# A change to a kernel

A Trainium2 kernel in raw Bass. Each change is traced through the code before it is run; then its result is given, and at the end why.

## The inputs

From the reference program:

~~~python
kernel_name = 'mk_cond_resid_d2_seqx_r4_7d1b5f'
~~~

The reference program's inputs, by name, type and shape:

~~~text
x: float32 [32, 256, 256]
fside_BxSxS_0: float32 [32, 256, 256]
itok_B_0_5: int32 [32]
condB_tauraws: float32 [32]
cond_256: float32 [32, 64]
condB_bn2: float32 [32]
cond_1024: float32 [32, 256]
L0_cond_braak_embed: float32 [6, 256]
L1_cond_tau_ctx: float32 []
L1_cond_Wg: float32 [256, 512]
L1_cond_bg: float32 [256]
L1_cond_Wn1: float32 [64, 256]
L1_cond_bn1: float32 [64]
L1_cond_Wsoma: float32 [256, 256]
L1_cond_bsoma: float32 [256]
L1_cond_Wtemp: float32 [256, 256]
L1_cond_btemp: float32 [256]
L1_cond_Wout: float32 [256, 256]
L1_cond_gamma: float32 [256]
L1_cond_beta: float32 [256]
~~~

## The kernel

This version passes the check below. Parts that the changes do not touch are left out, as marked.

~~~python
from contextlib import ExitStack
import concourse.bass as bass
from concourse import mybir
F32 = mybir.dt.float32
F32R = mybir.dt.float32r
I32 = mybir.dt.int32
ALU = mybir.AluOpType
ACT = mybir.ActivationFunctionType
AX_X = mybir.AxisListType.X
P = 128
def build(nc, x_pos, f_pos, x_chn, f_chn, stage, tau, wn2T, bn2, blendT, embed, tau_ctx, wgT, bg, wn1T, bn1, wsT, bs,
          wtT, bt, woT, gamma, beta, out):
    PAIRS, _, NB, ST, D = x_pos.shape
    _, _, CT, _, S = x_chn.shape
    B = PAIRS * NB
# ... lines 16 to 18 left out
    CH = 16
    REP = P // NT
    KT = S // (REP * CH)
    N = NB * S
    CHN = N // CH
    EPS = 1e-5
    HC = CH // 2
    GROUPS = [(j,) for j in range(HC)] + [(j, j + 1) for j in range(HC, CH, 2)]
    NG = len(GROUPS)
    def width(j):
        return max((CH - j + 1) // 2 * 2, HC)
    NPROD = 4
    NADD = CH - 1
    FAR_AFTER = 9
    bias_d = nc.dram_tensor("bias_rows", (PAIRS, NB, S), F32, kind="Internal").ap()
    with ExitStack() as ctx:
        def sb(name, shape, dt=F32):
            return ctx.enter_context(nc.sbuf_tensor(name, shape, dt))
        def sem(name):
            return ctx.enter_context(nc.semaphore(name))
        ident = sb("ident", [P, P])
        zeros = sb("zeros", [P, S])
        WgT = sb("WgT", [P, 2 * CT, D])
        Wn1T = sb("Wn1T", [P, CT, P])
        Wn2T = sb("Wn2T", [P, REP, NT])
        WsT = sb("WsT", [P, CT, D])
        WtT = sb("WtT", [P, CT, D])
        WoT = sb("WoT", [P, CT, D])
        gammaB = sb("gammaB", [P, D])
        betaB = sb("betaB", [P, D])
        bgC = sb("bgC", [P, CT])
        bsC = sb("bsC", [P, CT])
        btC = sb("btC", [P, CT])
# ... lines 52 to 57 left out
        decayX = sb("decayX", [P, S])
# ... lines 59 to 63 left out
        wrep = sb("wrep", [P, D])
        powers = sb("powers", [P, S + 1])
        chunkend = sb("chunkend", [P, P])
        leave = sb("leave", [P, P // CH, NT])
        read = sb("read", [P, KT, S])
        near = sb("near", [P, CH, D], F32R)
# ... lines 70 to 72 left out
        rowF = sb("rowF", [NSTAGE, 1])
        hot = sb("hot", [NSTAGE, B])
        emb = sb("emb", [NSTAGE, S])
        biasR = sb("biasR", [B, S])
        Wgh, Wgl = sb("Wgh", [P, CT, D], F32R), sb("Wgl", [P, CT, D], F32R)
        Wn1h, Wn1l = sb("Wn1h", [P, CT, P], F32R), sb("Wn1l", [P, CT, P], F32R)
        Wsh, Wsl = sb("Wsh", [P, CT, D], F32R), sb("Wsl", [P, CT, D], F32R)
        negHalf = sb("negHalf", [P, NB * ST])
        xn = sb("xn", [P, NB, ST, D])
        kn = sb("kn", [P, NB, ST, D])
        xT = sb("xT", [P, CT, NB, S])
        kT = sb("kT", [P, CT, NB, S])
        bias = sb("bias", [P, NB, S])
        qT = sb("qT", [P, CT, NB, S])
        prob = sb("prob", [P, NB, ST, S])
        probT = sb("probT", [P, ST, NB, S])
        rowmax = sb("rowmax", [P, NB, ST])
        negmax = sb("negmax", [P, NB, ST])
        rowsum = sb("rowsum", [P, NB, ST])
        rowinv = sb("rowinv", [P, NB, ST])
        x2n = sb("x2n", [P, NB, ST, D])
        x2b = sb("x2b", [P, 2, NB, ST, D])
        x2T = sb("x2T", [P, CT, NB, S])
        x2h, x2l = sb("x2h", [P, CT, NB, S], F32R), sb("x2l", [P, CT, NB, S], F32R)
        cxT = sb("cxT", [P, CT, NB, S])
# ... lines 98 to 106 stand in the diff
        prod = sb("prod", [P, NPROD, CT, N])
        farT = sb("farT", [P, CT, N])
        acc = sb("acc", [P, 2, CT, N])
        soma = sb("soma", [P, 2, CT, N])
        thT = sb("thT", [P, CT, N])
        sgT = sb("sgT", [P, CT, N])
        stats = sb("stats", [P, NB * ST, 6])
        both = sb("both", [P, NB * ST, 2])
        dif = sb("dif", [P, NB * ST])
        dif2 = sb("dif2", [P, NB * ST])
        mean = sb("mean", [P, NB * ST])
        varE = sb("varE", [P, NB * ST])
        rstd = sb("rstd", [P, NB * ST])
        cen = sb("cen", [P, NB * ST, D])
        y = sb("y", [P, 2, NB, ST, D])
        wide = prod[:, :, :, :].rearrange("p i t n -> p (i t n)").rearrange("p (j d) -> p j d", d=D)
        assert NPROD * CT * N == CH * D and CH % NPROD == 0
        nearP = [ctx.enter_context(nc.psum_tensor(f"nearP{i}", [P, CT, N], F32)) for i in range(2)]
        work = [ctx.enter_context(nc.psum_tensor(f"work{i}", [P, 2, N], F32)) for i in range(2)]
        w_in = sem("w_in")
        bias_out = sem("bias_out")
        x_in = sem("x_in")
        k_in = sem("k_in")
        xT_in = sem("xT_in")
        kT_in = sem("kT_in")
# ... lines 132 to 138 left out
        c_hot, c_blmax, c_w4 = sem("c_hot"), sem("c_blmax"), sem("c_w4")
        c_biasrow = sem("c_biasrow")
        c_chunkend, c_leave, c_const = sem("c_chunkend"), sem("c_leave"), sem("c_const")
        c_dve = sem("c_dve")
        q_pool = sem("q_pool")
        score_ps = sem("score_ps")
        max_dv, negmax_dv = sem("max_dv"), sem("negmax_dv")
        prob_sb = sem("prob_sb")
        rowinv_dv = sem("rowinv_dv")
        pT_ps, pT_sb = sem("pT_ps"), sem("pT_sb")
        att_ps = sem("att_ps")
        x2_dv = sem("x2_dv")
        x2b_pool = sem("x2b_pool")
        x2T_ps, x2T_sb = sem("x2T_ps"), sem("x2T_sb")
        x2h_sb, x2l_dv = sem("x2h_sb"), sem("x2l_dv")
        cx_dv = sem("cx_dv")
        h1_ps, h1_sb = sem("h1_ps"), sem("h1_sb")
        g_ps, thG_sb, g_dv = sem("g_ps"), sem("thG_sb"), sem("g_dv")
        m_ps, thM_sb, ms_dv = sem("m_ps"), sem("thM_sb"), sem("ms_dv")
        mN_ps, mN_sb = sem("mN_ps"), sem("mN_sb")
        lv_pool = sem("lv_pool")
        gn_ps, gn_sb = sem("gn_ps"), sem("gn_sb")
        st_ps, Hw_dv = sem("st_ps"), sem("Hw_dv")
        far_ps, far_sb = sem("far_ps"), sem("far_sb")
        near_ps, near_dv, near_pool = sem("near_ps"), sem("near_dv"), sem("near_pool")
# ... lines 164 to 170 stand in the diff
        NLOAD = 13 + 2 * REP
        NLATE = 2 + REP
        NZERO = 7
        def need(eng, s, value):
            if not isinstance(value, int) or value > 0:
                eng.wait_ge(s, value)
        def steps(eng, body):
            def peeled(s):
                body(s, s + 2 < PAIRS, s + 1 < PAIRS, 0 <= s < PAIRS, s >= 1, (s + 1) % 2, (s + 1) // 2)
            peeled(-1)
            peeled(0)
            with eng.Fori(0, (PAIRS - 4) // 2) as i:
                body(i * 2 + 1, True, True, True, True, 0, i + 1)
                body(i * 2 + 2, True, True, True, True, 1, i + 1)
            for s in range(PAIRS - 3, PAIRS + 1):
                peeled(s)
        block = ctx.enter_context(nc.Block())
        @block.sync
        def _(sp):
            def load_xT(pair):
                sp.dma_start(xT[:, :, :, :], x_chn[pair]).then_inc(xT_in, 16)
            def load_bias(pair):
                sp.dma_start(bias[:, :, :], bias_d[pair].partition_broadcast(P)).then_inc(bias_in, 16)
            def load_kT(pair):
                sp.dma_start(kT[:, :, :, :], f_chn[pair]).then_inc(kT_in, 16)
# ... lines 196 to 201 left out
            loads = [
# ... lines 203 to 207 left out
                (WtT[:, :, :], wtT.rearrange("(t p) n -> p t n", p=P)),
                (WoT[:, :, :], woT.rearrange("(t p) n -> p t n", p=P)),
                (gammaB[:, :], gamma.partition_broadcast(P)), (betaB[:, :], beta.partition_broadcast(P)),
                (bgC[:, :], bg), (bsC[:, :], bs), (btC[:, :], bt),
            ]
            for dst, src in loads:
                sp.dma_start(dst, src).then_inc(w_in, 16)
# ... lines 215 to 229 left out
            def load_next(s):
# ... lines 231 to 237 left out
                need(sp, x2_dv, (s + 2) * 4)
                load_xn(s + 2)
            def store_last(s, par):
                need(sp, y_dv, s * 4)
# ... lines 242 to 254 left out
        def _(pool):
            pool.memset(ident[:, :], 0.0).then_inc(c_zero, 1)
# ... lines 257 to 260 left out
            pool.memset(read[:, :, :], 0.0).then_inc(c_zero, 1)
            pool.memset(negHalf[:, :], -0.5).then_inc(c_zero, 1)
            pool.wait_ge(c_zero, NZERO)
            pool.affine_select(out=ident[:, :], in_=ident[:, :], compare_op=ALU.not_equal, fill=1.0, base=0,
# ... lines 265 to 267 left out
            pool.affine_select(out=leave[:, :, :], in_=leave[:, :, :], compare_op=ALU.is_ge, fill=0.0, base=0,
                               pattern=[[-CH, P // CH], [0, NT]], channel_multiplier=1).then_inc(c_mask, 1)
            pool.wait_ge(c_mask, 1)
            pool.affine_select(out=leave[:, :, :], in_=leave[:, :, :], compare_op=ALU.is_ge, fill=0.0,
                               base=CH - 1, pattern=[[CH, P // CH], [0, NT]],
# ... lines 273 to 275 left out
            def queries(pair):
# ... lines 277 to 279 left out
                pool.tensor_tensor(qT[:, :, :, :], xT[:, :, :, :],
                                   bias[:, :, :].unsqueeze(1).to_broadcast([P, CT, NB, S]),
                                   ALU.add).then_inc(q_pool, 1)
            queries(0)
            def body(s, n, a, r, z, pa, h):
                pr = 1 - pa
                def add(j):
                    if not r:
                        return
                    need(pool, near_dv, s * CH + j + 1)
                    if j == FAR_AFTER + 1:
                        need(pool, far_pool, s + 1)
                    elif j > 1:
                        need(pool, near_pool, s * NADD + j - 1)
                    d = acc[:, pr].rearrange("p t (c k) -> p t c k", k=CH)[:, :, :, j:CH]
                    src = prod[:, j % NPROD, :, 0:CHN * (CH - j)].rearrange("p t (c k) -> p t c k", k=CH - j)
                    pool.tensor_tensor(d, d, src, ALU.add).then_inc(near_pool, 1)
                    if j == FAR_AFTER:
                        need(pool, far_sb, (s + 1) * 2)
                        need(pool, near_pool, s * NADD + j)
                        pool.tensor_tensor(acc[:, pr], acc[:, pr], farT[:, :, :], ALU.add)\
                            .then_inc(far_pool, 1)
                for j in range(1, 5):
                    add(j)
                if n:
                    queries(s + 2)
                for j in range(5, 8):
                    add(j)
                if z:
                    tail(s)
                for j in range(8, 10):
                    add(j)
                if a:
                    need(pool, x2_dv, (s + 2) * 4)
                    if z:
                        need(pool, y_dv, s * 4)
                    bb = betaB[:, :].unsqueeze(1).to_broadcast([P, NB * ST, D])
                    pool.tensor_tensor(x2b[:, pa].rearrange("p b t d -> p (b t) d"),
                                       x2n[:, :, :, :].rearrange("p b t d -> p (b t) d"), bb,
                                       ALU.add).then_inc(x2b_pool, 1)
                for j in range(10, 12):
                    add(j)
                if a:
                    need(pool, mN_sb, s + 2)
                    if r:
                        need(pool, st_ps, (s + 1) * 4)
                    each = [P, NB * ST, P // CH, NT]
                    pool.tensor_tensor(lv[:, :, :, :], mN[:, :, :].unsqueeze(2).to_broadcast(each),
                                       leave[:, :, :].unsqueeze(1).to_broadcast(each),
                                       ALU.mult).then_inc(lv_pool, 1)
                for j in range(12, CH):
                    add(j)
            def tail(s):
                need(pool, var_dv, s)
                pool.tensor_tensor(rstd[:, :], varE[:, :], negHalf[:, :], ALU.pow).then_inc(rstd_pool, 1)
            steps(pool, body)
        @block.scalar
        def _(act):
            act.wait_ge(w_in, 16 * NLOAD)
            act.activation(alphaC[:, :], tauC[:, :], ACT.Exp).then_inc(c_exp, 1)
            act.activation(alphaX[:, :], tauX[:, :], ACT.Exp).then_inc(c_exp, 1)
            act.wait_ge(c_blmax, 1)
            for t in range(CT):
                act.activation(blT[:, t, :], blT[:, t, :], ACT.Exp, bias=blM[:, t:t + 1],
                               accum_out=blS[:, t:t + 1]).then_inc(c_blexp, 1)
# ... lines 345 to 367 stand in the diff
                        need(act, pT_ps, (s + 1) * 2 + t + 1)
                        act.copy(probT[:, t].rearrange("p b s -> p (b s)"), work[0][:, t, :]).then_inc(pT_sb, 1)
                if r:
                    for t in range(CT):
                        need(act, far_ps, s * 2 + t + 1)
# ... lines 373 to 378 stand in the diff
                                       bias=bsC[:, t:t + 1]).then_inc(soma_sb, 1)
                if a:
                    for t in range(CT):
# ... lines 382 to 389 stand in the diff
                                       scale=0.5).then_inc(thG_sb, 1)
                    need(act, m_ps, s + 2)
                    act.activation(thM[:, :], work[0][:, 0, :], ACT.Tanh, bias=bn2C[:, 0:1],
                                   scale=0.5).then_inc(thM_sb, 1)
                    need(act, mN_ps, s + 2)
                    if r:
                        need(act, lv_pool, s + 1)
                    act.activation(mN[:, :, :], work[0][:, 1, :].rearrange("p (q n) -> p q n", n=P)[:, :, 0:NT],
                                   ACT.Copy, bias=2.0).then_inc(mN_sb, 1)
            steps(act, body)
        @block.tensor
        def _(pe):
            pe.wait_ge(c_ident, 1)
            pe.wait_ge(c_hot, 1)
            pe.matmul(work[0][0:B, 0, 0:S], hot[:, :], emb[:, :], start=True, stop=True).then_inc(c_bias_ps, 1)
            pe.wait_ge(c_w4, 1)
            for t in range(CT):
                ins = pe.transpose(work[1][:, 0, t * P:(t + 1) * P],
                                   w4[:, t].rearrange("p r n -> p (r n)"), ident[:, :])
            ins.then_inc(c_wrep_ps, 1)
            pe.wait_ge(c_chunkend, 1)
            pe.transpose(work[1][:, 1, 0:P], chunkend[:, :], ident[:, :]).then_inc(c_leave_ps, 1)
            pe.wait_ge(c_const, 1)
            def transposes(dst, src_of, done):
                for t in range(2):
# ... lines 415 to 422 stand in the diff
                    ins.then_inc(done, 1)
            def thrice(dst, lh, ll, rh, rl, first, last):
                pe.matmul(dst, lh, rh, start=first, stop=False)
                pe.matmul(dst, ll, rh, start=False, stop=False)
                return pe.matmul(dst, lh, rl, start=False, stop=last)
            def flat(v, k):
                return v[:, k].rearrange("p b s -> p (b s)")
            def body(s, n, a, r, z, pa, h):
                pr = 1 - pa
                def near_group(g):
                    if not r:
                        return
# ... lines 435 to 456 stand in the diff
                        ins = pe.matmul(dst[:, m // 2, (m % 2) * D:(m % 2 + 1) * D],
                                        lv[:, b * ST + st, off:off + REP, :].rearrange("p c n -> p (c n)"),
                                        gn[:, b, st, :], start=True, stop=True)
                        if m % 2:
# ... lines 461 to 470 stand in the diff
                                                qT[:, k, b, t * P:(t + 1) * P], kT[:, k, b, :],
                                                start=(k == 0), stop=(k == CT - 1))
                        ins.then_inc(score_ps, 1)
                if r:
                    need(pe, g_dv, (s + 1) * 2)
                    for b in range(NB):
# ... lines 477 to 508 stand in the diff
                    for b in range(NB):
                        for t in range(ST):
                            for k in range(ST):
                                ins = pe.matmul(work[0][:, b, t * D:(t + 1) * D],
# ... lines 513 to 562 stand in the diff
                        if e == 0:
                            need(pe, cx_dv, (s + 2) * 4)
                        for k in range(CT):
# ... lines 566 to 585 stand in the diff
            chain = [0]
            def link(ins):
                chain[0] += 1
                ins.then_inc(c_dve, 1)
                dve.wait_ge(c_dve, chain[0])
            dve.wait_ge(w_in, 16 * NLOAD)
            dve.wait_ge(c_row, 1)
            link(dve.tensor_copy(stF[:, :], stI[:, :]))
            link(dve.tensor_copy(rowF[:, :], rowI[:, :]))
            dve.tensor_scalar(hot[:, :], stF[:, :], rowF[:, 0:1], None, ALU.is_equal).then_inc(c_hot, 1)
            link(dve.tensor_reduce(blM[:, :], blT[:, :, :], AX_X, ALU.max))
            dve.tensor_scalar(blM[:, :], blM[:, :], -1.0, None, ALU.mult).then_inc(c_blmax, 1)
            dve.wait_ge(c_exp, 2)
            for a_ in (alphaC, alphaX):
                link(dve.tensor_scalar(a_[:, :], a_[:, :], 1.0, None, ALU.add))
                link(dve.reciprocal(a_[:, :], a_[:, :]))
            dve.wait_ge(c_zero, NZERO)
            dve.tensor_scalar(decayX[:, :], zeros[:, :], alphaX[:, 0:1], None, ALU.add)
            dve.memset(powers[:, 0:1], 1.0)
            link(dve.tensor_tensor_scan(powers[:, 1:S + 1], alphaC[:, 0:1].to_broadcast([P, S]), zeros[:, :],
                                        1.0, ALU.mult, ALU.add))
            ce = chunkend[:, :].rearrange("p (c k) -> p c k", k=CH)
            for k in range(CH):
                ins = dve.tensor_copy(ce[:, :, k], powers[:, CH - 1 - k:CH - k].to_broadcast([P, P // CH]))
            ins.then_inc(c_chunkend, 1)
            dve.wait_ge(c_blexp, CT)
            link(dve.reciprocal(blR[:, :], blS[:, :]))
            for t in range(CT):
                for r in range(REP):
                    ins = dve.tensor_scalar(w4[:, t, r, :], blT[:, t, :], blR[:, t:t + 1], 0.25,
                                            ALU.mult, ALU.mult)
            ins.then_inc(c_w4, 1)
            for c in range(S // CH - 1):
                kk, m, t0 = c % REP, c // REP, (c + 1) * CH
                dve.tensor_copy(read[kk * NT:(kk + 1) * NT, m, t0:S], powers[kk * NT:(kk + 1) * NT, 1:1 + S - t0])
            dve.wait_ge(c_bias_ps, 1)
            dve.tensor_copy(biasR[:, :], work[0][0:B, 0, 0:S]).then_inc(c_biasrow, 1)
            dve.wait_ge(c_wrep_ps, 1)
            link(dve.tensor_copy(wrep[:, :], work[1][:, 0, 0:D]))
            dve.wait_ge(c_leave_ps, 1)
            dve.tensor_copy(leave[:, :, :],
                            work[1][:, 1, 0:NT].unsqueeze(1).to_broadcast([P, P // CH, NT])).then_inc(c_leave, 1)
            for j in range(CH):
                ins = dve.tensor_scalar(wide[:, j, :], wrep[:, :], powers[:, j:j + 1], None, ALU.mult)
            link(ins)
            link(dve.tensor_copy(near[:, :, :], wide))
            for r in range(1, REP, 2):
                rows = slice(r * NT, (r + 1) * NT)
                dve.tensor_tensor(near[rows], wide[rows], near[rows].bitcast(F32), ALU.subtract)
            for v in (bgC, btC, bn2C):
                dve.tensor_scalar(v[:, :], v[:, :], 0.5, None, ALU.mult)
            link(dve.tensor_scalar(WoT[:, :, :], WoT[:, :, :], 0.5, None, ALU.mult))
            dve.wait_ge(w_late, 16 * NLATE)
            for w, hi, lo in ((WgT[:, 0:CT, :], Wgh, Wgl), (Wn1T[:, :, :], Wn1h, Wn1l), (WsT[:, :, :], Wsh, Wsl)):
                link(dve.tensor_copy(hi[:, :, :], w))
                ins = dve.tensor_tensor(lo[:, :, :], w, hi[:, :, :].bitcast(F32), ALU.subtract)
            ins.then_inc(c_const, 1)
            for par in range(2):
                dve.memset(y[:, par, 0, 0, 0:1], 0.0).then_inc(y_out[par], 16)
            def body(s, n, a, r, z, pa, h):
                def near_group(g):
                    if not r:
                        return
                    need(dve, near_ps, s * NG + g + 1)
                    at = 0
# ... lines 651 to 657 stand in the diff
                        else:
                            need(dve, near_pool, s * NADD + (j - NPROD if j >= NPROD else j - NPROD + 1))
# ... lines 660 to 678 stand in the diff
                        dve.tensor_reduce(rowmax[:, b, :], work[0][:, b, :].rearrange("p (t s) -> p t s", s=S),
                                          AX_X, ALU.max).then_inc(max_dv, 1)
# ... lines 681 to 706 stand in the diff
                    if r:
                        need(dve, x2b_pool, s + 1)
                    for b in range(NB):
                        need(dve, att_ps, (s + 1) * 2 + b + 1)
                        for t in range(ST):
                            dve.scalar_tensor_tensor(
# ... lines 713 to 719 stand in the diff
                        dve.tensor_tensor(x2l[:, k].rearrange("p b s -> p (b s)"), work[0][:, k, :],
                                          x2h[:, k].rearrange("p b s -> p (b s)").bitcast(F32),
                                          ALU.subtract).then_inc(x2l_dv, 1)
# ... lines 723 to 735 stand in the diff
                    dve.tensor_tensor(dif[:, :], stats[:, :, 1], stats[:, :, 4], ALU.subtract)\
                       .then_inc(both_dv, 1)
                    need(dve, both_dv, s * 2)
                    dve.tensor_scalar(mean[:, :], both[:, :, 0], 0.5, None, ALU.mult).then_inc(mean_dv, 1)
                    dve.tensor_tensor(dif2[:, :], dif[:, :], dif[:, :], ALU.mult).then_inc(mean_dv, 1)
                    dve.tensor_scalar(varE[:, :], both[:, :, 1], 1.0 / D, EPS, ALU.mult, ALU.add)\
                       .then_inc(mean_dv, 1)
                    need(dve, mean_dv, s * 3)
# ... lines 744 to 756 stand in the diff
                    need(dve, cen_dv, s * 4)
                    need(dve, y_out[pa], h * 16)
                    for q in range(NB * ST):
# ... lines 760 to 769 stand in the diff
           L1_cond_Wtemp, L1_cond_btemp, L1_cond_Wout, L1_cond_gamma, L1_cond_beta):
    import numpy as np
    import concourse.bacc as bacc
    from concourse.bass_utils import run_bass_kernel_spmd
    def by_partition(v):
        return np.asarray(v).reshape(-1, P).T
    B, S, D = x.shape
    NB = 2
    def by_position(v):
        return np.asarray(v).reshape(B // NB, NB, S // P, P, D).transpose(0, 3, 1, 2, 4)
    def by_channel(v):
        return np.asarray(v).reshape(B // NB, NB, S, D // P, P).transpose(0, 4, 3, 1, 2)
    arrays = {
        "x_pos": by_position(x), "f_pos": by_position(fside_BxSxS_0),
        "x_chn": by_channel(x), "f_chn": by_channel(fside_BxSxS_0), "stage": itok_B_0_5, "tau": condB_tauraws,
        "wn2T": np.asarray(cond_256).T, "bn2": condB_bn2, "blendT": np.asarray(cond_1024).T,
        "embed": L0_cond_braak_embed, "tau_ctx": np.asarray(L1_cond_tau_ctx).reshape(1),
        "wgT": np.asarray(L1_cond_Wg).T, "bg": by_partition(L1_cond_bg), "wn1T": np.asarray(L1_cond_Wn1).T,
        "bn1": L1_cond_bn1, "wsT": np.asarray(L1_cond_Wsoma).T, "bs": by_partition(L1_cond_bsoma),
        "wtT": np.asarray(L1_cond_Wtemp).T, "bt": by_partition(L1_cond_btemp), "woT": np.asarray(L1_cond_Wout).T,
        "gamma": L1_cond_gamma, "beta": L1_cond_beta,
    }
    arrays = {"in_" + k: np.ascontiguousarray(v) for k, v in arrays.items()}
    nc = bacc.Bacc("TRN2", target_bir_lowering=False, num_devices=1)
    args = [nc.dram_tensor(k, v.shape, mybir.dt.from_np(v.dtype), kind="ExternalInput").ap()
# ... lines 795 to 798 left out
    return got.transpose(0, 2, 3, 1, 4).reshape(B, S, D)
~~~

## The check

Each version is built for the chip and then run in the instruction-level simulator with its race detector on. The run must end, and the outputs must be finite and agree with the reference within bounds. A version can fail by a data race, a semaphore race, a deadlock, NaN or inf, wrong values, a read of memory that it has not written, or a refusal by the build. The simulator fills memory that was never written with NaN and refuses most reads of bytes that still belong to an earlier tile. The race detector takes semaphore waits and drains, with what follows from them, as order. Queue order serves between TensorE's matmuls and transposes, except in the row-tile case below; on another engine it does not order a compute instruction's write after an earlier compute instruction's read, whatever the distance. It also counts as data races, when nothing orders them, two engines on one PSUM bank and 32-partition quadrant, reads included; two matmuls from different row tiles of one tiling mode into one bank and quadrant; and two Pool instructions in which different Q7 cores both read or both write the same 16 partitions, the cores being counted from each operand's start partition. A wait on an engine's compute instruction covers its earlier compute instructions. Most reads of SBUF or PSUM bytes last written under another tensor's name are refused, padding included.

## Change 1, to the kernel above

~~~diff
--- before.py
+++ after.py
@@ -98,9 +98,9 @@
         h1 = sb("h1", [P, N])
         thM = sb("thM", [P, N])
         mN = sb("mN", [P, NB * ST, NT])
-        ms = sb("ms", [P, N], F32R)
+        ms = sb("ms", [P, 2, N], F32R)
         thG = sb("thG", [P, CT, N])
-        gT = sb("gT", [P, CT, N])
+        gT = sb("gT", [P, 2, CT, N])
         gn = sb("gn", [P, NB, ST, D])
         lv = sb("lv", [P, NB * ST, P // CH, NT])
         Hw = sb("Hw", [P, NB, KT, D])
@@ -164,7 +164,7 @@
         far_pool = sem("far_pool")
         soma_ps, soma_sb = sem("soma_ps"), sem("soma_sb")
         tg_ps, tg_sb, sg_dv = sem("tg_ps"), sem("tg_sb"), sem("sg_dv")
-        o_ps = sem("o_ps")
+        o_ps, o_sb = sem("o_ps"), sem("o_sb")
         st_dv, both_dv, mean_dv, var_dv = sem("st_dv"), sem("both_dv"), sem("mean_dv"), sem("var_dv")
         rstd_pool = sem("rstd_pool")
         cen_dv, y_dv = sem("cen_dv"), sem("y_dv")
@@ -345,23 +345,26 @@
             act.wait_ge(c_const, 1)
             def body(s, n, a, r, z, pa, h):
                 pr = 1 - pa
+                def exps(b):
+                    need(act, negmax_dv, (s + 1) * 2 + b + 1)
+                    if b == 0 and r:
+                        need(act, rowinv_dv, s + 1)
+                    for t in range(ST):
+                        act.activation(prob[:, b, t, :], work[0][:, b, t * S:(t + 1) * S], ACT.Exp,
+                                       bias=negmax[:, b, t:t + 1],
+                                       accum_out=rowsum[:, b, t:t + 1]).then_inc(prob_sb, 1)
+                if a:
+                    exps(0)
                 if r:
                     for b in range(NB):
                         need(act, gn_ps, s * 2 + b + 1)
                         act.copy(gn[:, b].rearrange("p t d -> p (t d)"), work[1][:, b, :]).then_inc(gn_sb, 1)
                 if a:
-                    for b in range(NB):
-                        need(act, negmax_dv, (s + 1) * 2 + b + 1)
-                        if b == 0 and r:
-                            need(act, rowinv_dv, s + 1)
-                        for t in range(ST):
-                            act.activation(prob[:, b, t, :], work[0][:, b, t * S:(t + 1) * S], ACT.Exp,
-                                           bias=negmax[:, b, t:t + 1],
-                                           accum_out=rowsum[:, b, t:t + 1]).then_inc(prob_sb, 1)
+                    exps(1)
                 if z:
                     for t in range(CT):
                         need(act, tg_ps, (s - 1) * 2 + t + 1)
-                        act.activation(thT[:, t, :], nearP[0][:, t, :], ACT.Tanh, bias=btC[:, t:t + 1],
+                        act.activation(thT[:, t, :], work[1][:, t, :], ACT.Tanh, bias=btC[:, t:t + 1],
                                        scale=0.5).then_inc(tg_sb, 1)
                 if a:
                     for t in range(ST):
@@ -373,6 +376,7 @@
                         if t == 0:
                             need(act, far_pool, s)
                         act.copy(farT[:, t, :], work[1][:, t, :]).then_inc(far_sb, 1)
+                if r:
                     for t in range(CT):
                         need(act, soma_ps, s * 2 + t + 1)
                         act.activation(soma[:, pr, t, :], work[1][:, t, :], ACT.Gelu,
@@ -382,8 +386,17 @@
                         need(act, x2T_ps, (s + 1) * 2 + t + 1)
                         act.copy(x2h[:, t].rearrange("p b s -> p (b s)"), work[0][:, t, :]).then_inc(x2h_sb, 1)
                         act.copy(x2T[:, t].rearrange("p b s -> p (b s)"), work[0][:, t, :]).then_inc(x2T_sb, 1)
+                if a:
                     need(act, h1_ps, s + 2)
                     act.activation(h1[:, :], work[0][:, 0, :], ACT.Gelu, bias=bn1C[:, 0:1]).then_inc(h1_sb, 1)
+                if z:
+                    for b in range(NB):
+                        need(act, o_ps, (s - 1) * 2 + b + 1)
+                        if b == 0:
+                            need(act, y_dv, (s - 1) * 4)
+                        act.copy(cen[:, b * ST:(b + 1) * ST, :].rearrange("p t d -> p (t d)"),
+                                 work[1][:, b, :]).then_inc(o_sb, 1)
+                if a:
                     for t in range(CT):
                         need(act, g_ps, (s + 1) * 2 + t + 1)
                         act.activation(thG[:, t, :], work[1][:, t, :], ACT.Tanh, bias=bgC[:, t:t + 1],
@@ -415,8 +428,9 @@
                     for i in range(N // P):
                         ins = pe.transpose(dst[:, t, i * P:(i + 1) * P], src_of(t, i), ident[:, :])
                     ins.then_inc(done, 1)
-            def project(dst, weights, parts, done):
+            def project(dst, weights, parts, done, free):
                 for e in range(CT):
+                    free(e)
                     for k, part in enumerate(parts):
                         ins = pe.matmul(dst[:, e, :], weights[:, k, e * P:(e + 1) * P], part,
                                         start=(k == 0), stop=(k == len(parts) - 1))
@@ -435,22 +449,19 @@
                     p = nearP[g % 2]
                     if g == 0:
                         need(pe, ms_dv, (s + 1) * 2)
-                        if z:
-                            need(pe, tg_sb, s * 2)
-                    elif g == 1:
-                        need(pe, Hw_dv, s * 4 + 2)
-                    else:
-                        need(pe, near_dv, s * CH + GROUPS[g - 2][-1] + 1)
+                    last = GROUPS[g - 2][-1] + 1 if g >= 2 else GROUPS[NG - 2 + g][-1] + 1 - CH
+                    need(pe, near_dv, s * CH + last)
                     for t in range(CT):
                         at = 0
                         for j in GROUPS[g]:
                             k = width(j)
                             ins = pe.matmul(p[:, t, at:at + CHN * k], near[:, j, t * P:(t + 1) * P],
-                                            ms[:, :].rearrange("p (c k) -> p c k", k=CH)[:, :, 0:k],
+                                            ms[:, pr, :].rearrange("p (c k) -> p c k", k=CH)[:, :, 0:k],
                                             start=True, stop=True)
                             at += CHN * k
                     ins.then_inc(near_ps, 1)
-                def states(b, dst):
+                def states(b):
+                    dst = work[1]
                     for m in range(KT):
                         st = m // (KT // ST)
                         off = (m % (KT // ST)) * REP
@@ -461,10 +472,10 @@
                             ins.then_inc(st_ps, 1)
                 if a:
                     need(pe, q_pool, s + 2)
-                    if r:
-                        need(pe, mN_sb, s + 1)
                     need(pe, kT_in, (s + 2) * 16)
                     for b in range(NB):
+                        if r:
+                            need(pe, mN_sb if b else thM_sb, s + 1)
                         for t in range(ST):
                             for k in range(CT):
                                 ins = pe.matmul(work[0][:, b, t * S:(t + 1) * S],
@@ -477,32 +488,27 @@
                         for t in range(ST):
                             for k in range(CT):
                                 ins = pe.transpose(work[1][:, b, t * D + k * P:t * D + (k + 1) * P],
-                                                   gT[:, k, b * S + t * P:b * S + (t + 1) * P], ident[:, :])
+                                                   gT[:, pr, k, b * S + t * P:b * S + (t + 1) * P], ident[:, :])
                         ins.then_inc(gn_ps, 1)
+                near_group(0)
+                near_group(1)
                 if z:
                     need(pe, near_pool, s * NADD)
-                    project(nearP[0], WtT, [acc[:, pa, k, :] for k in range(CT)], tg_ps)
-                if r:
-                    if z:
-                        need(pe, near_dv, s * CH)
-                    need(pe, lv_pool, s + 1)
-                    need(pe, gn_sb, (s + 1) * 2)
-                    states(0, nearP[1])
-                    states(1, work[1])
+                    if not r:
+                        need(pe, o_sb, (s - 1) * 2)
+                    project(work[1], WtT, [acc[:, pa, k, :] for k in range(CT)], tg_ps,
+                            lambda e: r and need(pe, gn_sb, s * 2 + e + 1))
+                near_group(2)
                 if a:
                     need(pe, prob_sb, (s + 2) * 4)
                     transposes(work[0], lambda t, i: prob[:, i // ST, i % ST, t * P:(t + 1) * P], pT_ps)
-                near_group(0)
-                if r:
-                    need(pe, Hw_dv, (s + 1) * 4)
-                    for t in range(CT):
-                        for b in range(NB):
-                            for m in range(KT):
-                                ins = pe.matmul(work[1][:, t, b * S:(b + 1) * S],
-                                                Hw[:, b, m, t * P:(t + 1) * P], read[:, m, :],
-                                                start=(m == 0), stop=(m == KT - 1))
-                        ins.then_inc(far_ps, 1)
-                near_group(1)
+                if r:
+                    need(pe, lv_pool, s + 1)
+                    if z:
+                        need(pe, tg_sb, s * 2)
+                    need(pe, gn_sb, (s + 1) * 2)
+                    states(0)
+                near_group(3)
                 if a:
                     need(pe, pT_sb, (s + 2) * 2)
                     need(pe, k_in, (s + 2) * 16)
@@ -513,50 +519,59 @@
                                                 probT[:, k, b, t * P:(t + 1) * P], kn[:, b, k, :],
                                                 start=(k == 0), stop=(k == ST - 1))
                         ins.then_inc(att_ps, 1)
-                near_group(2)
-                if r:
-                    need(pe, far_sb, (s + 1) * 2)
+                if r:
+                    need(pe, Hw_dv, s * 4 + 2)
+                    states(1)
+                near_group(4)
+                if r:
+                    need(pe, Hw_dv, (s + 1) * 4)
+                    for t in range(CT):
+                        for b in range(NB):
+                            for m in range(KT):
+                                ins = pe.matmul(work[1][:, t, b * S:(b + 1) * S],
+                                                Hw[:, b, m, t * P:(t + 1) * P], read[:, m, :],
+                                                start=(m == 0), stop=(m == KT - 1))
+                        ins.then_inc(far_ps, 1)
+                        near_group(5 + t)
+                if r:
                     for e in range(CT):
+                        need(pe, far_sb, s * 2 + e + 1)
                         cols = slice(e * P, (e + 1) * P)
                         for k in range(CT):
                             ins = thrice(work[1][:, e, :], Wsh[:, k, cols], Wsl[:, k, cols], flat(x2h, k),
                                          flat(x2l, k), k == 0, k == CT - 1)
                         ins.then_inc(soma_ps, 1)
-                near_group(3)
                 if a:
                     need(pe, x2_dv, (s + 2) * 4)
                     transposes(work[0], lambda t, i: x2n[:, i // ST, i % ST, t * P:(t + 1) * P], x2T_ps)
-                near_group(4)
+                near_group(7)
+                if a:
+                    need(pe, x2T_sb, (s + 2) * 2)
+                    need(pe, x2l_dv, (s + 2) * 2)
+                    for k in range(CT):
+                        ins = thrice(work[0][:, 0, :], Wn1h[:, k, :], Wn1l[:, k, :], flat(x2h, k),
+                                     flat(x2l, k), k == 0, k == CT - 1)
+                    ins.then_inc(h1_ps, 1)
                 if z:
                     need(pe, sg_dv, s * 2)
-                    if r:
-                        need(pe, soma_sb, (s + 1) * 2)
-                    else:
-                        need(pe, cen_dv, (s - 1) * 4)
                     for b in range(NB):
+                        if r:
+                            need(pe, soma_sb, s * 2 + b + 1)
                         for t in range(ST):
                             for k in range(CT):
                                 ins = pe.matmul(work[1][:, b, t * D:(t + 1) * D],
                                                 sgT[:, k, b * S + t * P:b * S + (t + 1) * P], WoT[:, k, :],
                                                 start=(k == 0), stop=(k == CT - 1))
                         ins.then_inc(o_ps, 1)
-                near_group(5)
-                if a:
-                    need(pe, x2T_sb, (s + 2) * 2)
-                    need(pe, x2l_dv, (s + 2) * 2)
-                    for k in range(CT):
-                        ins = thrice(work[0][:, 0, :], Wn1h[:, k, :], Wn1l[:, k, :], flat(x2h, k),
-                                     flat(x2l, k), k == 0, k == CT - 1)
-                    ins.then_inc(h1_ps, 1)
-                near_group(6)
-                if a:
-                    if z:
-                        need(pe, cen_dv, s * 4)
-                    elif r:
+                near_group(8)
+                if a:
+                    if r and not z:
                         need(pe, soma_sb, (s + 1) * 2)
                 for e in range(CT):
                     if a:
                         cols = slice(e * P, (e + 1) * P)
+                        if z:
+                            need(pe, o_sb, (s - 1) * 2 + e + 1)
                         for k in range(CT):
                             thrice(work[1][:, e, :], Wgh[:, k, cols], Wgl[:, k, cols], flat(x2h, k),
                                    flat(x2l, k), k == 0, False)
@@ -566,20 +581,18 @@
                             ins = pe.matmul(work[1][:, e, :], WgT[:, CT + k, cols], flat(cxT, k),
                                             start=False, stop=(k == CT - 1))
                         ins.then_inc(g_ps, 1)
-                    near_group(7 + e)
+                    near_group(9 + e)
                 if a:
                     need(pe, h1_sb, s + 2)
                     pe.matmul(work[0][:, 0, :], Wn2T[:, :, :].rearrange("p r n -> p (r n)"), h1[:, :],
                               start=True, stop=True).then_inc(m_ps, 1)
-                near_group(9)
+                near_group(11)
                 if a:
                     need(pe, thM_sb, s + 2)
                     for i in range(N // P):
                         ins = pe.transpose(work[0][:, 1, i * P:(i + 1) * P], thM[:, i * P:(i + 1) * P],
                                            ident[:, :])
                     ins.then_inc(mN_ps, 1)
-                near_group(10)
-                near_group(11)
             steps(pe, body)
         @block.vector
         def _(dve):
@@ -651,7 +664,7 @@
                     for j in GROUPS[g]:
                         n, m = width(j), CH - j
                         src = nearP[g % 2][:, :, at:at + CHN * n].rearrange("p t (c k) -> p t c k", k=n)
-                        gv = gT[:, :, :].rearrange("p t (c k) -> p t c k", k=CH)
+                        gv = gT[:, 1 - pa].rearrange("p t (c k) -> p t c k", k=CH)
                         dst = prod[:, j % NPROD, :, 0:CHN * m].rearrange("p t (c k) -> p t c k", k=m)
                         if j == 0:
                             dst = acc[:, 1 - pa].rearrange("p t (c k) -> p t c k", k=CH)
@@ -660,19 +673,20 @@
                         dve.tensor_tensor(dst, src[:, :, :, 0:m], gv[:, :, :, 0:m], ALU.mult)\
                            .then_inc(near_dv, 1)
                         at += CHN * n
-                if r:
-                    need(dve, thM_sb, s + 1)
-                    dve.tensor_scalar(ms[:, :], thM[:, :], 2.0, None, ALU.add).then_inc(ms_dv, 1)
-                    need(dve, ms_dv, s * 2 + 1)
-                    up = slice(P // 2, P)
-                    dve.scalar_tensor_tensor(out=ms[up, :], in0=thM[up, :], scalar=2.0,
-                                             in1=ms[up, :].bitcast(F32), op0=ALU.add, op1=ALU.subtract)\
-                       .then_inc(ms_dv, 1)
-                    for t in range(CT):
-                        need(dve, thG_sb, s * 2 + t + 1)
-                        dve.scalar_tensor_tensor(out=gT[:, t, :], in0=thG[:, t, :], scalar=1.0,
-                                                 in1=x2T[:, t].rearrange("p b s -> p (b s)"),
-                                                 op0=ALU.add, op1=ALU.mult).then_inc(g_dv, 1)
+                def gate(t):
+                    need(dve, thG_sb, (s + 1) * 2 + t + 1)
+                    if t == 0 and r:
+                        need(dve, gn_ps, s * 2)
+                    dve.scalar_tensor_tensor(out=gT[:, pa, t, :], in0=thG[:, t, :], scalar=1.0,
+                                             in1=x2T[:, t].rearrange("p b s -> p (b s)"),
+                                             op0=ALU.add, op1=ALU.mult).then_inc(g_dv, 1)
+                def weigh_states(b):
+                    for k in range(2):
+                        need(dve, st_ps, s * 4 + 2 * b + k + 1)
+                        dve.tensor_tensor(
+                            Hw[:, b, 2 * k:2 * k + 2, :],
+                            work[1][:, k, :].rearrange("p (m d) -> p m d", d=D),
+                            wrep[:, :].unsqueeze(1).to_broadcast([P, 2, D]), ALU.mult).then_inc(Hw_dv, 1)
                 if a:
                     for b in range(NB):
                         need(dve, score_ps, (s + 1) * 2 + b + 1)
@@ -681,26 +695,24 @@
                         need(dve, max_dv, (s + 1) * 2 + b + 1)
                         dve.tensor_scalar(negmax[:, b, :], rowmax[:, b, :], -1.0, None, ALU.mult)\
                            .then_inc(negmax_dv, 1)
+                near_group(0)
+                near_group(1)
                 if z:
                     for t in range(CT):
                         need(dve, tg_sb, (s - 1) * 2 + t + 1)
                         dve.scalar_tensor_tensor(out=sgT[:, t, :], in0=thT[:, t, :], scalar=1.0,
                                                  in1=soma[:, pa, t, :], op0=ALU.add, op1=ALU.mult)\
                            .then_inc(sg_dv, 1)
-                if r:
-                    for b in range(NB):
-                        for k in range(2):
-                            need(dve, st_ps, s * 4 + 2 * b + k + 1)
-                            dve.tensor_tensor(
-                                Hw[:, b, 2 * k:2 * k + 2, :],
-                                (work[1] if b else nearP[1])[:, k, :].rearrange("p (m d) -> p m d", d=D),
-                                wrep[:, :].unsqueeze(1).to_broadcast([P, 2, D]), ALU.mult).then_inc(Hw_dv, 1)
-                near_group(0)
+                near_group(2)
+                if r:
+                    weigh_states(0)
                 if a:
                     need(dve, prob_sb, (s + 2) * 4)
                     dve.reciprocal(rowinv[:, :, :], rowsum[:, :, :]).then_inc(rowinv_dv, 1)
-                near_group(1)
-                near_group(2)
+                near_group(3)
+                if r:
+                    weigh_states(1)
+                near_group(4)
                 if a:
                     need(dve, rowinv_dv, s + 2)
                     need(dve, x_in, (s + 2) * 16)
@@ -713,7 +725,8 @@
                                 out=x2n[:, b, t, :], in0=work[0][:, b, t * D:(t + 1) * D],
                                 scalar=rowinv[:, b, t:t + 1], in1=xn[:, b, t, :],
                                 op0=ALU.mult, op1=ALU.add).then_inc(x2_dv, 1)
-                near_group(3)
+                near_group(5)
+                near_group(6)
                 if a:
                     for k in range(CT):
                         need(dve, x2T_sb, (s + 1) * 2 + k + 1)
@@ -723,13 +736,13 @@
                         for b in range(NB):
                             dve.tensor_tensor_scan(cxT[:, k, b, :], decayX[:, :], x2T[:, k, b, :], 0.0,
                                                    ALU.mult, ALU.add).then_inc(cx_dv, 1)
-                near_group(4)
+                near_group(7)
                 if z:
                     for q in range(NB * ST):
                         b, t = q // ST, q % ST
                         if t == 0:
-                            need(dve, o_ps, (s - 1) * 2 + b + 1)
-                        dve.bn_stats(stats[:, q, :], work[1][:, b, t * D:(t + 1) * D]).then_inc(st_dv, 1)
+                            need(dve, o_sb, (s - 1) * 2 + b + 1)
+                        dve.bn_stats(stats[:, q, :], cen[:, q, :]).then_inc(st_dv, 1)
                     need(dve, st_dv, s * 4)
                     dve.tensor_tensor(both[:, :, :], stats[:, :, 1:3], stats[:, :, 4:6], ALU.add)\
                        .then_inc(both_dv, 1)
@@ -744,13 +757,13 @@
                     dve.scalar_tensor_tensor(out=varE[:, :], in0=dif2[:, :], scalar=0.25, in1=varE[:, :],
                                              op0=ALU.mult, op1=ALU.add).then_inc(var_dv, 1)
                     for q in range(NB * ST):
-                        b, t = q // ST, q % ST
                         dve.scalar_tensor_tensor(
-                            out=cen[:, q, :], in0=work[1][:, b, t * D:(t + 1) * D], scalar=mean[:, q:q + 1],
+                            out=cen[:, q, :], in0=cen[:, q, :], scalar=mean[:, q:q + 1],
                             in1=gammaB[:, :], op0=ALU.subtract, op1=ALU.mult).then_inc(cen_dv, 1)
-                near_group(5)
-                near_group(6)
-                near_group(7)
+                near_group(8)
+                near_group(9)
+                if a:
+                    gate(0)
                 if z:
                     need(dve, rstd_pool, s)
                     need(dve, x2b_pool, s)
@@ -760,10 +773,18 @@
                         dve.scalar_tensor_tensor(
                             out=y[:, pa, q // ST, q % ST, :], in0=cen[:, q, :], scalar=rstd[:, q:q + 1],
                             in1=x2b[:, pa, q // ST, q % ST, :], op0=ALU.mult, op1=ALU.add).then_inc(y_dv, 1)
-                near_group(8)
-                near_group(9)
                 near_group(10)
+                if a:
+                    gate(1)
                 near_group(11)
+                if a:
+                    need(dve, thM_sb, s + 2)
+                    dve.tensor_scalar(ms[:, pa, :], thM[:, :], 2.0, None, ALU.add).then_inc(ms_dv, 1)
+                    need(dve, ms_dv, (s + 1) * 2 + 1)
+                    up = slice(P // 2, P)
+                    dve.scalar_tensor_tensor(out=ms[up, pa, :], in0=thM[up, :], scalar=2.0,
+                                             in1=ms[up, pa, :].bitcast(F32), op0=ALU.add, op1=ALU.subtract)\
+                       .then_inc(ms_dv, 1)
             steps(dve, body)
 def kernel(x, fside_BxSxS_0, itok_B_0_5, condB_tauraws, cond_256, condB_bn2, cond_1024, L0_cond_braak_embed,
            L1_cond_tau_ctx, L1_cond_Wg, L1_cond_bg, L1_cond_Wn1, L1_cond_bn1, L1_cond_Wsoma, L1_cond_bsoma,
~~~

### Trace

1. Hunks, in order.
   - Buffers: `ms` becomes [P,2,N], `gT` becomes [P,2,CT,N], and semaphore `o_sb` is new.
   - ACT: exps are split around the gn copies, `thT` is read from work[1], and work[1] is copied into `cen` with `o_sb`.
   - PE: `project` gains `free(e)`. `near_group` gets new waits and `ms[:, pr]`, and `states(b)` always targets work[1]. Scores wait per bank, gn reads `gT[:, pr]`, and the blocks are reordered around near groups 0..11.
   - DVE: `gate(t)` and the ms writes move to the end of the preceding step. `weigh_states` is split, bn_stats and centring read `cen`, and the near groups are redistributed.

2. Shapes. `work[0][:, b, t*D..]` with ST slices filling N=NB*S gives D=256 and CT=2. With S=256, N=512, REP=4, NT=32, KT=4, the assert holds: 4*2*512=16*256. PSUM is unchanged: four tensors of two banks, eight banks in all.

3. SBUF space. `ms` adds 2 KiB and `gT` adds 4 KiB.
   - Through `near`, printed tensors come to about 39.5 KiB. `emb` and `biasR` add 2, the split weights 10, xn..probT 30, and x2n..cxT 28.
   - h1..Hw add 36.5 (h1 2, thM 2, mN 0.5, ms 4, thG 4, gT 8, gn 4, lv 4, Hw 8). prod..sgT add 44, cen and y 12.
   - The sum is 202 KiB = 206,848 bytes, plus some hundreds of bytes of small tensors. The omitted declarations include w4 (1,024) and blT (256). About 209,000 bytes stands against 208 KiB = 212,992, the usable size the Trainium skill's SBUF page gives. It appears to fit.

4. ms. DVE in step s writes `ms[:, pa]` and brings ms_dv to (s+2)*2. PE in step s waits `(s+1)*2`, i.e. step s-1, whose pa equals this pr. The inner wait `(s+1)*2+1` is 1 at s=-1, correct. The slot's older readers are the near matmuls of step s-1, covered by DVE's near_ps waits. `thM` is rewritten in step s+1 only after m_ps, which follows x2_dv of s+1, later on DVE than the ms reads.

5. gT. After step s g_dv is (s+2)*2, and PE waits `(s+1)*2` at the next gn. Is DVE's near-group read ordered after its own gate write? near_ps of group 0 comes from PE after the g_dv wait, so yes. Overwriting `gT[:, pa]`: PE's gn read in step s-1 is covered by `gn_ps, s*2`. DVE's own reads in step s-1 need more than queue order. near_group(4) waits near_pool s*15, and Pool's adds of step s-1 waited for near_dv up to s*16. That closes it.

6. nearP. GROUPS has 12 entries, the last two ending at 13 and 15. g=0 waits s*16-2, g=1 waits s*16, and g=2 waits s*16+1. These are exactly the last reads of the same buffer. At s=0 the first two need no wait. PE issues groups 0..11 once each, in order (5+t gives 5,6; 9+e gives 9,10). DVE does the same.

7. acc and prod. j=0 writes acc[pr] without a wait. Its last reader is the PE projection of step s-1, and DVE waited for tg_sb in that step. For j=1 the wait is s*15-2, the add of j=13 that last read prod[1]. Correct.

8. work[1] in a middle step, per bank.
   - gn: `g_dv (s+1)*2` implies that thG was copied out.
   - tg: bank e waits gn_sb s*2+e+1.
   - states(0): tg_sb s*2 and gn_sb (s+1)*2.
   - states(1): Hw_dv s*4+2, so both banks have been read.
   - far: Hw_dv (s+1)*4.
   - soma: far_sb s*2+e+1.
   - o: soma_sb s*2+b+1.
   - g: o_sb (s-1)*2+e+1.

   At s=0, `r and not z` waits soma_sb 2. At s=-1 the setup reads precede c_const. At s=PAIRS-1 o comes last; step PAIRS waits o_sb (s-1)*2 before projecting. Its o waits sg_dv s*2, which follows both tanh reads. No two engines meet in a bank.

9. work[0]. Score b=0 waits thM_sb s+1: bank 0 was last read by the thM activation. b=1 waits mN_sb s+1: bank 1 was last read by the mN copy. The transposes into work[0] wait prob_sb (s+2)*4, att waits pT_sb, x2T waits x2_dv, and h1 waits x2T_sb and x2l_dv. Wn2 waits h1_sb. All hold.

10. cen. Three hazards arise.
    - ACT overwriting while y of step s-1 reads: `y_dv, (s-1)*4` is the count after step s-1.
    - DVE in-place centring after bn_stats: `st_dv s*4` orders the write after the reads.
    - y reads after `cen_dv s*4`.

    The copy is PSUM to SBUF on ACT, which is legal. DVE waits o_sb for both b before touching cen.

11. Other write-after-read pairs. `thT` is rewritten after tg_ps of step s, and PE passed sg_dv (s-1)*2 before that. `soma[:, pr]` was read by sgT in step s-1, and PE passed sg_dv (s-1)*2 in that step, before the soma matmuls whose soma_ps ACT waits for. x2h is rewritten after x2T_ps, issued after soma on PE. `x2T` and `thG` are rewritten after x2_dv and cx_dv of the next step, later than the gates. `prob` is overwritten after negmax, which follows score_ps and so the older PE reads. gn is rewritten after gn_ps, Hw after st_ps. rowsum is guarded by rowinv_dv s+1 before exps(0).

12. Deadlock around Pool. Pool runs adds 1-4, queries, adds 5-7, tail (var_dv s), adds 8-9, far add, x2b (y_dv s*4), adds 10-11, lv (mN_sb s+2), adds 12-15.
    - DVE's var comes after near group 7 and needs o_sb, from PE after group 7 and h1.
    - Groups 8 and 9 (j=8..11) need adds 4..7. gate(0) needs g_ps e=0, issued before PE group 9. y needs tail. Group 10 needs adds 8 and 9, both ahead of Pool's y wait.
    - gate(1) needs g e=1, issued before PE group 10. Group 11 needs adds 10 and 11, ahead of lv. PE group 11 needs near_dv for j=11 only, then mN_ps releases lv.

    No cycle.

13. Deadlock earlier in the step. DVE groups 0 and 1, then sgT: PE projects after groups 0,1 with near_pool s*15, which Pool reaches once lv of step s-1 passes. ACT reaches thT after exps(1), and negmax precedes the groups on DVE. Then group 2, weigh(0), rowinv, group 3, weigh(1), group 4, x2 matches PE's group 2, prob transposes, states(0), group 3, att, states(1), group 4. PE groups 5,6,7 need DVE groups 3,4,5. DVE group 5 follows x2, whose att is already issued. PE's x2T wait on x2_dv follows, and ACT's order (far, soma, x2T, h1, o, thG) matches PE's. No cycle.

14. Omitted lines. The queries guard and parts of the sync loads are not printed and not changed. Their visible semaphores keep their per-step counts.

15. Forecast. No fault is found. The riskiest new access is `gT[:, pa]` written one step early, closed by `need(dve, gn_ps, s * 2)` together with the near_pool waits. Next is `cen` reused as the landing buffer, closed by `need(act, y_dv, (s - 1) * 4)`. The small omitted declarations leave a slight space doubt. The version should pass.

Verdict before the run: it passes the check (chance of passing: 90 in 100).

### Result

The version passed the check.

## Why change 1 passed

A near version failed with a data race:

~~~text
RaceCondition: Single-core race (core 0)
WRITE(x2h) without proper synchronization with prior op READ(x2h) which is PE instruction #149, but this WRITE is only synchronized with PE instructions through #137.
Prior Instruction I-1269 :  PE Matmult out=[dt.float32@work1_set+512:[[1024, 128], [1, 512]]] in=[dt.float32r@x2h_set:[[1024, 128], [1, 512]], dt.float32r@Wsl_set+128:[[512, 128], [1, 128]]] start_tensor_calc=False stop_tensor_calc=False tile_size=(128, 128) tile_position=(0, 0) 
Current Instruction I-786 : ACT TensorCopy wait:S[x2T_ps]>=3 out=[dt.float32r@x2h_set:[[1024, 128], [1, 512]]] in=[dt.float32@work0_set:[[1024, 128], [1, 512]]]  update:S[x2h_sb]++1
~~~

From that version to this one (the hunks that bear on the fault; 2 others are left out):

~~~diff
--- before.py
+++ after.py
@@ -377,4 +377,9 @@
                             need(act, far_pool, s)
                         act.copy(farT[:, t, :], work[1][:, t, :]).then_inc(far_sb, 1)
+                if r:
+                    for t in range(CT):
+                        need(act, soma_ps, s * 2 + t + 1)
+                        act.activation(soma[:, pr, t, :], work[1][:, t, :], ACT.Gelu,
+                                       bias=bsC[:, t:t + 1]).then_inc(soma_sb, 1)
                 if a:
                     for t in range(CT):
@@ -382,9 +387,4 @@
                         act.copy(x2h[:, t].rearrange("p b s -> p (b s)"), work[0][:, t, :]).then_inc(x2h_sb, 1)
                         act.copy(x2T[:, t].rearrange("p b s -> p (b s)"), work[0][:, t, :]).then_inc(x2T_sb, 1)
-                if r:
-                    for t in range(CT):
-                        need(act, soma_ps, s * 2 + t + 1)
-                        act.activation(soma[:, pr, t, :], work[1][:, t, :], ACT.Gelu,
-                                       bias=bsC[:, t:t + 1]).then_inc(soma_sb, 1)
                 if a:
                     need(act, h1_ps, s + 2)
@@ -534,7 +534,4 @@
                         ins.then_inc(far_ps, 1)
                         near_group(5 + t)
-                if a:
-                    need(pe, x2_dv, (s + 2) * 4)
-                    transposes(work[0], lambda t, i: x2n[:, i // ST, i % ST, t * P:(t + 1) * P], x2T_ps)
                 if r:
                     for e in range(CT):
@@ -545,4 +542,7 @@
                                          flat(x2l, k), k == 0, k == CT - 1)
                         ins.then_inc(soma_ps, 1)
+                if a:
+                    need(pe, x2_dv, (s + 2) * 4)
+                    transposes(work[0], lambda t, i: x2n[:, i // ST, i % ST, t * P:(t + 1) * P], x2T_ps)
                 near_group(7)
                 if a:
~~~

The place that could most easily have broken is `x2h`, which has one buffer. The soma matmuls of step s read the previous pair's `x2h` through `flat(x2h, k)`, and in the same step ACT overwrites it with the next pair's.

In the near version PE issued the x2T transposes before the soma matmuls, and ACT copied into `x2h` before its `soma_ps` waits. The only wait on the copy was then `x2T_ps`, which covers the transposes and earlier PE work, but not the later soma matmuls. The message shows this at s=0: the wait is `S[x2T_ps]>=3`, that is (s+1)*2+1. The unordered read is PE #149, the `Wsl` product into `work1_set+512` (e=1), while the write is ordered only through #137.

The passing version has two orderings. PE finishes issuing soma before `transposes(work[0], ..., x2T_ps)`, so the `x2T_ps` wait covers the reads, by the check's rule that a wait on an engine's compute instruction covers its earlier compute instructions. ACT also passes `need(act, soma_ps, s * 2 + t + 1)` for both t before the copy. By the code either move alone would order this pair (not run). `x2l` follows, since DVE writes it after `x2T_sb`.

On a chip. No chip run of this version is shown, and a pass in the simulator leaves that open.

The trace in hindsight. The forecast was right. Step 11 decided it: "x2h is rewritten after x2T_ps, issued after soma on PE" is exactly the order the near version lacked. Step 13 lists the matching ACT order, soma before x2T, but only to rule out a deadlock. The last step named `gT` and `cen` as the riskiest accesses, not `x2h`.

One sentence of step 10 is too strong: DVE does not wait `o_sb` for both b before touching `cen`. It waits for b=0, runs bn_stats on that half, then waits for b=1; its writes to `cen` come after both waits. Each read still follows the copy of its own half, so the verdict stands. The other steps hold. The recount gives 202 KiB of printed tensors, near-group waits of s*16-2, s*16 and s*16+1, and an add count of s*15-2 for j=1.

The result settles the space doubt left by the omitted declarations, and the unprinted parts named in step 14, for this check only. The space step took the sizes of `w4` and `blT` from left-out lines.

To carry over. When PE blocks are reordered around a single-buffered operand that another engine refills, check that the semaphore the refill waits on is incremented by a PE matmul or transpose issued after the last matmul reading the old contents, or that the refilling engine has already waited for that matmul, directly or through another engine's waits.
